# A change to a kernel

A Trainium2 kernel in raw Bass. Each change is traced through the code before it is run; then its result is given, and at the end why.

## The inputs

The reference program's inputs, by name, type and shape:

~~~text
x: float32 [32, 64, 128]
ctx_1024: float32 [32, 64, 128]
fside_BxSx3_0: float32 [32, 64, 3]
L0_attn_gain: float32 []
L0_attn_w_q: float32 [128, 128]
L0_attn_w_k: float32 [128, 128]
L0_attn_w_v: float32 [128, 128]
L0_attn_w_o: float32 [128, 128]
L0_xattn_Wq: float32 [128, 128]
L0_xattn_bq: float32 [128]
L0_xattn_Wk: float32 [128, 128]
L0_xattn_bk: float32 [128]
L0_xattn_Wv: float32 [128, 128]
L0_xattn_bv: float32 [128]
L0_xattn_Wo: float32 [128, 128]
L0_xattn_bo: float32 [128]
L0_ffn_w_gate: int32 [384, 128]
L0_ffn_w_up: int32 [384, 128]
L0_ffn_w_down: int32 [128, 384]
L1_attn_w_q: float32 [128, 128]
L1_attn_s_q: float32 []
L1_attn_b_q: float32 [128]
L1_attn_w_k: float32 [128, 128]
L1_attn_s_k: float32 []
L1_attn_b_k: float32 [128]
L1_attn_w_v: float32 [128, 128]
L1_attn_s_v: float32 []
L1_attn_b_v: float32 [128]
L1_attn_w_o: float32 [128, 128]
L1_attn_s_o: float32 []
L1_attn_b_o: float32 [128]
L1_xattn_Wq: float32 [128, 128]
L1_xattn_bq: float32 [128]
L1_xattn_Wk: float32 [128, 128]
L1_xattn_bk: float32 [128]
L1_xattn_Wv: float32 [128, 128]
L1_xattn_bv: float32 [128]
L1_xattn_Wo: float32 [128, 128]
L1_xattn_bo: float32 [128]
L1_xattn_P: float32 [16, 16]
L1_ffn_w_gate: float32 [384, 128]
L1_ffn_w_up: float32 [384, 128]
L1_ffn_w_down: float32 [128, 384]
L2_attn_w_attn: float32 [128, 384]
L2_attn_w_proj: float32 [128, 128]
L2_xattn_ln_m_g: float32 [128]
L2_xattn_ln_m_b: float32 [128]
L2_xattn_ln_l_g: float32 [128]
L2_xattn_ln_l_b: float32 [128]
L2_xattn_Wq: float32 [128, 1024]
L2_xattn_Wkv: float32 [128, 2048]
L2_xattn_Wout: float32 [1024, 128]
L2_ffn_base_w: float32 [128, 128]
L2_ffn_base_b: float32 [128]
L2_ffn_lora_A: float32 [8, 128, 16]
L2_ffn_lora_B: float32 [8, 16, 128]
L2_ffn_router_w: float32 [8, 128]
L2_ffn_router_b: float32 [8]
L3_attn_Wq: float32 [128, 128]
L3_attn_Wk: float32 [128, 128]
L3_attn_Wv: float32 [128, 128]
L3_attn_conv_q: float32 [128, 4]
L3_attn_conv_k: float32 [128, 4]
L3_attn_conv_v: float32 [128, 4]
L3_attn_Wb: float32 [128, 4]
L3_attn_fir_s: float32 [128, 3]
L3_attn_fir_m: float32 [128, 15]
L3_attn_fir_l: float32 [128, 64]
L3_attn_gW1: float32 [2688, 256]
L3_attn_gb1: float32 [256]
L3_attn_gW2: float32 [256, 20]
L3_attn_gb2: float32 [20]
L3_attn_log_tau: float32 [4]
L3_attn_eps_logit: float32 [4, 5]
L3_attn_norm_w: float32 [32]
L3_attn_Wo: float32 [128, 128]
L3_xattn_Wq: float32 [128, 128]
L3_xattn_bq: float32 [128]
L3_xattn_Wk: float32 [128, 128]
L3_xattn_bk: float32 [128]
L3_xattn_Wv: float32 [128, 128]
L3_xattn_bv: float32 [128]
L3_xattn_Wo: float32 [128, 128]
L3_xattn_bo: float32 [128]
L3_ffn_router_w: float32 [128, 8]
L3_ffn_w1: float32 [8, 128, 128]
L3_ffn_w2: float32 [8, 128, 128]
L3_ffn_shared_gate_up: float32 [128, 256]
L3_ffn_shared_down: float32 [128, 128]
L3_ffn_shared_gate_w: float32 [128, 1]
~~~

## The kernel

This version passes the check below. Parts that the changes do not touch are left out, as marked.

~~~python
from contextlib import ExitStack
import numpy as np
import concourse.bass as bass
from concourse import mybir
ALU = mybir.AluOpType
ACT = mybir.ActivationFunctionType
AX = mybir.AxisListType.X
F32 = mybir.dt.float32
I32 = mybir.dt.int32
P = 128
SEQ = 64
B = 32
NTOK = B * SEQ
NT = NTOK // P
NS = 2
TS = 2
ST = TS * P
SQ = ST // SEQ
NITER = NT // (NS * TS)
H, HD = 16, 8
GR = 4
# ... lines 22 to 31 left out
def constants():
# ... lines 33 to 43 left out
    c["low1"] = (i32 == j32 + 1) & (i32 % 2 == 1)
    c["first_half"] = ((i // 32) % 2 == 0)
    c["ident32"] = (i % 32 == np.arange(32)[None, :])
# ... lines 47 to 52 stand in the diff
    c["sin_sel"] = np.pad(np.where(rows == d % 4, np.where(d < 4, -1.0, 1.0), 0.0), ((0, P - 8), (0, 0)))
    c["cos_sel"] = np.pad((rows - 4 == d % 4) * 1.0, ((0, P - 8), (0, 0)))
    k = np.arange(156)[None, :]
# ... lines 56 to 65 left out
    at, n = {}, 0
    for name, w in widths:
        at[name] = (n, w)
# ... lines 69 to 71 left out
A_W = [("L0a_gain", 1)] + [(f"L0x_{n}", w) for n, w in (("Wq", P), ("Wk", P), ("Wv", P), ("Wo", P), ("bq", 1),
# ... lines 73 to 75 left out
      [(f"L1x_{n}", w) for n, w in (("Wq", P), ("Wk", P), ("Wv", P), ("Wo", P), ("bq", 1), ("bk", 1), ("bv", 1),
       ("bo", P), ("P", H))]
RAW_W = [("L0a_w", 4 * P), ("L1f_w", 9 * P)]
# ... lines 79 to 90 stand in the diff
CW, NCW = offsets(C_W)
class Line:
    def __init__(self, sem, label, known):
        self.sem, self.label, self.known, self.made, self.n = sem, label, known, {}, 0
    def up(self, name=None):
        self.n += 1
        if name:
            assert name not in self.made, name
            self.made[name] = self.n
        return self.sem, 1
    def at(self, name):
        return self.sem, self.known.get((self.label, name), 1)
    def now(self):
        return self.sem, self.n
class Stream:
    def __init__(self, sems, label, known):
        self.pe, self.act, self.dve, self.pool = (Line(s, (label, n), known) for n, s in enumerate(sems))
# ... lines 108 to 110 left out
def bc(ap, axis, n):
    u = ap.unsqueeze(axis)
    shape = list(u.shape)
    shape[axis] = n
    return u.to_broadcast(shape)
def take_turns(programs):
    left = list(programs)
    steps = 0
    while left:
        for p in list(left):
            if next(p, "end") == "end":
# ... lines 122 to 128 stand in the diff
            return es.enter_context(nc.sbuf_tensor(name, shape, dt))
        def sem(name):
            return es.enter_context(nc.semaphore(name))
        X = sb("X", [P, NT, P])
        CT = sb("CT", [P, NTOK])
        CN = sb("CN", [P, NTOK])
# ... lines 135 to 144 stand in the diff
        MASKS = sb("MASKS", [P, 24])
        SM = sb("SM", [P, 64])
        PR5 = sb("PR5", [P, 44])
        PS = [es.enter_context(nc.psum_tensor(f"PS{s}", [P, 4, 512], F32)) for s in range(NS)]
        T, A, V, G, S = nc.tensor, nc.scalar, nc.vector, nc.gpsimd, nc.sync
        engine_names = ("pe", "act", "dve", "pool")
        main = Stream([sem(f"{e}_main") for e in engine_names], "main", known)
        streams = [Stream([sem(f"{e}_stream{s}") for e in engine_names], s, known)
                   for s in range(NS)]
        for s, st in enumerate(streams):
# ... lines 155 to 172 left out
        th = sb("th", [P, NT, 4])
# ... lines 174 to 178 left out
        def cc(name):
            o, w = CONST[name]
            return CC[:, o:o + w]
        def wa(name):
            o, w = AW[name]
            return WA[:, o:o + w]
        def wc(name):
            o, w = CW[name]
            return WC[:, o:o + w]
        ident = cc("ident")
        flat = AR[:, :, :].rearrange("p s n -> p (s n)")
        raw = flat[:, 0:NRAW]
        intw = flat[:, NRAW:NRAW + 9 * P].bitcast(I32)
        ctok = flat[:, 4096:4096 + NTOK].rearrange("p (t d) -> p t d", d=P)
        cnt = flat[:, 4096 + NTOK:4096 + 2 * NTOK].rearrange("p (t d) -> p t d", d=P)
        stat = flat[:, 8704:8704 + NSTAT]
        fs = flat[:, 14336:14336 + NT * 3].rearrange("p (t c) -> p t c", c=3)
        w4 = raw[:, 0:4 * P].rearrange("p (w d) -> p w d", d=P)
        sq4 = flat[:, 14464:14464 + 4 * P].rearrange("p (w d) -> p w d", d=P)
# ... lines 198 to 211 stand in the diff
        S.dma_start(WC[:, :], cw_d).then_inc(wc_there, 16)
        every = [main, *streams]
        names = {}
        def all_done():
            lines = [line for st in every for line in st.lines if line.n]
            for eng in (T, A, V, G, S):
                for line in lines:
                    eng.wait_ge(line.sem, line.n)
            sems = [line.sem.num for st in every for line in st.lines]
# ... lines 221 to 226 left out
        def vector_prologue():
            v, a, g = main.dve, main.act, main.pool
            V.wait_ge(ctx_there, 16)
# ... lines 230 to 232 left out
            for t in range(NT):
                V.bn_aggr(mv2[:, t, :], bn6[:, t, :]).then_inc(*v.up("ctx.var" if t == NT - 1 else None))
            V.memset(SM[:, :], 0.0).then_inc(*v.up())
            V.wait_ge(raw_there, 16)
            V.tensor_reduce(s9[:, :], w9, AX, ALU.max, apply_absolute_value=True).then_inc(*v.up())
# ... lines 238 to 402 left out
        def scalar_norm(st, k):
            yield
            A.wait_ge(*st.pe.at(f"{k}.xt"))
            A.copy(st.xt[:, :], st.ps[:, 0, 0:ST]).then_inc(*st.act.up(f"{k}.xt"))
            yield
# ... lines 408 to 414 left out
        def scalar_values(st, k, bank):
            A.wait_ge(*st.pe.at(f"{k}.values"))
            for g in range(2):
                rows = slice(64 * g, 64 * g + 64)
# ... lines 419 to 450 left out
        def tensor_weigh(st, k, AT, line, ready):
# ... lines 452 to 455 left out
            for r in range(GR):
                T.wait_ge(*line.at(f"{ready}{r}"))
                for h in range(2):
                    for q in range(SQ):
                        o = (r * SQ + q) * P + SEQ * h
                        rows = slice(64 * (q % 2), 64 * (q % 2) + 64)
# ... lines 462 to 490 left out
        def tensor_attention(st, k, w, src, mix=False, rope=False):
# ... lines 492 to 518 left out
            else:
# ... lines 520 to 523 left out
                for q in range(SQ):
                    for r in range(GR):
                        rows = slice(32 * r, 32 * r + 32)
# ... lines 527 to 540 left out
        def scalar_attention(st, k, w, masks=None, mix=None, rope=False, scale_v=1.0):
# ... lines 542 to 545 left out
            if mix is not None:
# ... lines 547 to 551 left out
                for g in range(H):
                    if g % 8 >= 5:
                        A.activation(qp[:, :, g, :], qf.rearrange("p (q t) -> p q t", q=SQ), ACT.Copy,
                                     scale=mix[:, g:g + 1]).then_inc(*a.up(f"{k}.qp{g}"))
            else:
                km = ar[:, 2 * ST:4 * ST].rearrange("p (q h t) -> p q h t", q=SQ, h=2)
                if rope:
# ... lines 559 to 562 left out
                    for n, (dst, mask) in enumerate(((qm, "parity"), (km, "pair"))):
                        A.activation(dst[:, :, 1, :], rq[:, 0, n, :].rearrange("p (q t) -> p q t", q=SQ), ACT.Copy,
                                     scale=cc(mask)[:, 1:2]).then_inc(*a.up(f"{k}.operands" if n else None))
                else:
                    for h in range(2):
                        o = masks + 4 + 2 * h
                        A.activation(km[:, :, h, :], ps[:, 2, 0:ST].rearrange("p (q t) -> p q t", q=SQ), ACT.Identity,
                                     scale=MASKS[:, o:o + 1], bias=MASKS[:, o + 1:o + 2]).then_inc(*a.up())
# ... lines 571 to 582 left out
        def vector_attention(st, k, w, masks=None, mix=None, rope=None, scale_o=1.0):
# ... lines 584 to 634 left out
        def tensor_l0_attention(st):
# ... lines 636 to 638 left out
            vt, mm = ar[:, 1024:1024 + ST], ar[:, 2048:2560]
# ... lines 640 to 649 left out
            for q in range(SQ):
                rows = slice(SEQ * (q % 2), SEQ * (q % 2) + SEQ)
# ... lines 652 to 662 left out
            for q in range(SQ):
                rows = slice(SEQ * (q % 2), SEQ * (q % 2) + SEQ)
# ... lines 665 to 813 left out
        def vector_part_a(st, i):
# ... lines 815 to 827 left out
            V.tensor_reduce(st.sc[:, 4:5], st.xt[:, :], AX, ALU.max, apply_absolute_value=True).then_inc(*v.up())
# ... lines 829 to 840 left out
        V.memset(SM[:, :], 0.0).then_inc(*main.dve.up())
        all_done()
        with nc.Fori(0, NITER) as i:
            steps = [take_turns([part(st, i) for st in streams])
# ... lines 845 to 850 stand in the diff
        TH = [flat[:, 13312 + 1536 * n:14848 + 1536 * n].rearrange("p (k n) -> p k n", k=3) for n in range(2)]
        NC = 4
        CH = NTOK // NC
        XY = mybir.AxisListType.XY
        bank = [PS[n // 4][:, n % 4, :] for n in range(8)]
        def chunk(t, c):
            return t[:, :, c * CH:(c + 1) * CH]
        def tensor_scale(name, col, after=None):
            p, v = main.pe, main.dve
            if after:
                T.wait_ge(*v.at(f"{after}.scale"))
            T.wait_ge(*v.at(f"{name}.most"))
            T.transpose(bank[7][0:1, 0:P], col, ident).then_inc(*p.up(f"{name}.row"))
            T.wait_ge(*v.at(f"{name}.top"))
            T.matmul(bank[7][:, P:P + 1], lhsT=cc("one_row")[0:1, :], rhs=top[:, :], start=True, stop=True).then_inc(
                *p.up(f"{name}.top"))
        def vector_scale(name, dst, factor=None):
            p, v = main.pe, main.dve
            V.wait_ge(*p.at(f"{name}.row"))
            V.tensor_reduce(top[:, :], bank[7][0:1, 0:P], AX, ALU.max).then_inc(*v.up(f"{name}.top"))
# ... lines 871 to 893 left out
            tensor_scale("up", AM[:, 9:10])
# ... lines 895 to 951 left out
        def vector_l1_ffn():
# ... lines 953 to 1008 left out
            V.tensor_scalar(CN[:, :], CN[:, :], wc("L2x_mg"), wc("L2x_mb"), ALU.mult, ALU.add).then_inc(*v.up())
# ... lines 1010 to 1018 left out
        def scalar_prepare_c():
            a = main.act
            A.wait_ge(wc_there, 16)
            A.activation(PR5[:, 4:24], wc("L3a_eps"), ACT.Tanh, scale=0.5).then_inc(*a.up("paths.tanh"))
            A.activation(SM[:, 0:4], wc("L3a_tau"), ACT.Abs).then_inc(*a.up())
            A.wait_ge(*a.now())
            A.activation(SM[:, 0:4], SM[:, 0:4], ACT.Exp, scale=-1.0).then_inc(*a.up())
            A.wait_ge(*a.now())
            A.activation(SM[:, 0:4], SM[:, 0:4], ACT.Ln, bias=1.0).then_inc(*a.up("paths.log"))
        def vector_prepare_c():
            a, v, ta = main.act, main.dve, SM[:, 0:4]
            V.wait_ge(*a.at("paths.log"))
            V.scalar_tensor_tensor(ta, wc("L3a_tau"), 0.0, ta, ALU.max, ALU.add).then_inc(*v.up())
            V.tensor_scalar(PR5[:, 4:24], PR5[:, 4:24], 0.1, 0.1, ALU.mult, ALU.add).then_inc(*v.up())
            V.wait_ge(*v.now())
            V.tensor_scalar(ta, ta, 0.5, None, ALU.add).then_inc(*v.up())
            V.tensor_reduce(PR5[:, 28:32], PR5[:, 4:24].rearrange("p (h c) -> p h c", c=5), AX, ALU.add).then_inc(*v.up())
# ... lines 1036 to 1044 stand in the diff
        def tensor_l2_attention(st):
            k, ps, ar = "L2a", st.ps, st.ar
            w = wc("L2a_w")
            dst = ar[:, 1024:2048].rearrange("p (k q h t) -> p k q h t", k=2, q=SQ, h=2)
            yield from tensor_norm(st, k)
            T.wait_ge(*st.act.at(f"{k}.xt"))
# ... lines 1051 to 1058 left out
            for q in range(SQ):
                for r in range(GR):
                    rows = slice(32 * r, 32 * r + 32)
# ... lines 1062 to 1073 left out
        def scalar_l2_attention(st):
            k, ps, ar, a = "L2a", st.ps, st.ar, st.act
            lo, f = ar[:, 0:512], ar[:, 512:1024]
# ... lines 1077 to 1082 left out
            for h in range(2):
                A.activation(dst[:, 1, :, h, :], f[:, ST:2 * ST].rearrange("p (q t) -> p q t", q=SQ), ACT.Copy,
                             scale=cc("pair")[:, h:h + 1]).then_inc(*a.up(f"{k}.keys" if h else None))
# ... lines 1086 to 1091 left out
        def vector_l2_attention(st):
            k, ps, ar, v = "L2a", st.ps, st.ar, st.dve
            lo, f = ar[:, 0:512], ar[:, 512:1024]
# ... lines 1095 to 1127 left out
        def tensor_l2_cross(st):
# ... lines 1129 to 1139 left out
            for half in range(TS):
                k = f"L2x{half}"
                q0 = 2 * half
                kvt = st.kvt[:, q0:q0 + 2, :]
# ... lines 1144 to 1199 left out
        def scalar_l2_cross(st):
# ... lines 1201 to 1206 left out
            A.activation(st.kvt[:, :, SEQ:KV2], ps[:, 0, 0:ST].rearrange("p (q t) -> p q t", q=SQ), ACT.Identity,
                         scale=wc("L2x_lg"), bias=wc("L2x_lb")).then_inc(*a.up("L2x.latents"))
# ... lines 1209 to 1301 left out
                V.tensor_tensor(ties, ties, bc(cc("before").rearrange("p (e j) -> p e j", e=NE), 1, TS),
                                ALU.mult).then_inc(*v.up())
# ... lines 1304 to 1307 left out
        def tensor_l2_ffn(st):
            k, ps, ar = "L2f", st.ps, st.ar
            ws = ar[:, 0:ST].rearrange("p (j n) -> p j n", j=TS)
            wt = ar[:, ST:2 * ST]
# ... lines 1312 to 1342 left out
        def vector_l2_ffn(st):
# ... lines 1344 to 1363 left out
            V.tensor_reduce(mx, lg, AX, ALU.add).then_inc(*v.up())
# ... lines 1365 to 1369 left out
            V.tensor_tensor(lg, lg, bc(mx, 2, NE), ALU.mult).then_inc(*v.up())
# ... lines 1371 to 1381 left out
        def pool_l2_ffn(st):
            k = "L2f"
            yield from pool_norm(st, k)
            G.tensor_tensor(st.xb[:, :, :], st.x[:, :, :], bc(wc("L2f_bb"), 1, TS), ALU.add).then_inc(
# ... lines 1386 to 1403 stand in the diff
                    return ar[:, D0 + base + 256 * k:D0 + base + 256 * k + 256].rearrange("p (n k) -> p n k", k=32)
                self.gram, self.g32 = blocks(0, 1280), blocks(1, 1280)
# ... lines 1406 to 1414 left out
        def tensor_l3_attention(st):
            k, ps, sc, d = "L3a", st.ps, st.sc, Delta(st)
            p, a, v = st.pe, st.act, st.dve
            def products(name, bank, lhs, rhs, pair=0):
                for n in range(8):
                    for b, rows in enumerate(d.quarters):
                        src = d.quarters[b ^ pair]
                        m = T.matmul(ps[rows, bank, n * 32:(n + 1) * 32], lhsT=lhs[src, n, :], rhs=rhs(src, n),
                                     start=True, stop=True)
# ... lines 1424 to 1436 stand in the diff
                for j in range(TS):
                    m = T.matmul(ps[:, 2, 16 + (n * TS + j) * 4:16 + (n * TS + j) * 4 + 4],
# ... lines 1439 to 1450 stand in the diff
                        t0, t1 = j * P + 32 * b, j * P + 32 * (b ^ 1 if b % 2 == 0 else b)
                        for o, t in ((0, t0), (64, t1)):
                            T.matmul(ps[rows, h, o + j * 32:o + j * 32 + 32], lhsT=d.k_t[feats, t0:t0 + 32],
                                     rhs=d.k_t[feats, t:t + 32], start=True, stop=True)
# ... lines 1455 to 1463 left out
            T.wait_ge(*a.at(f"{k}.g32"))
            for n in range(1, 5):
# ... lines 1466 to 1471 stand in the diff
                else:
# ... lines 1473 to 1478 stand in the diff
            products(f"{k}.z", 1, d.g32, lambda src, n: d.yv[src, n, :], pair=1)
            yield
            T.wait_ge(*v.at(f"{k}.z"))
            products(f"{k}.w", 2, d.ttc, lambda src, n: d.zv[src, n, :])
            yield
            T.wait_ge(*v.at(f"{k}.w"))
            for n in range(8):
                for g in range(2):
                    rows = slice(64 * g, 64 * g + 64)
                    m = T.matmul(ps[rows, 0, n * 32:(n + 1) * 32], lhsT=d.lt[rows, n, :], rhs=d.wv[rows, n, :],
# ... lines 1489 to 1499 stand in the diff
                m = T.transpose(ps[0:80, 0, j * P:(j + 1) * P], sc[:, 320 + 80 * j:400 + 80 * j], ident)
            m.then_inc(*p.up(f"{k}.moments"))
            yield
            T.wait_ge(*a.at(f"{k}.moments"))
# ... lines 1504 to 1523 left out
            for j in range(TS):
                m = T.matmul(ps[:, 3, ST + j * P:ST + (j + 1) * P], lhsT=st.ot[:, j * P:(j + 1) * P], rhs=wc("L3a_Wo"),
                             start=True, stop=True)
            m.then_inc(*p.up(f"{k}.out"))
            yield
# ... lines 1529 to 1557 stand in the diff
                   ps[:, :, 0:64].rearrange("p h (j k) -> p h j k", j=TS)).then_inc(*a.up(f"{k}.gc"))
            A.activation(d.g32.rearrange("p (h j) k -> p h j k", h=4),
# ... lines 1560 to 1573 stand in the diff
            yield
            A.wait_ge(*p.at(f"{k}.hidden"))
            for c in range(2):
                A.activation(d.hg[:, c * ST:(c + 1) * ST], ps[:, 1, c * ST:(c + 1) * ST], ACT.Gelu,
                             bias=wc("L3a_gb1")[:, c:c + 1]).then_inc(*a.up(f"{k}.gelu" if c else None))
# ... lines 1579 to 1584 left out
            A.square(d.sq2, d.o).then_inc(*a.up(f"{k}.mixed_squares"))
            A.wait_ge(*p.at(f"{k}.mixture_t"))
            A.copy(st.ot[:, :], ps[:, 3, 0:ST]).then_inc(*a.up(f"{k}.mixture_t"))
            yield
            yield
# ... lines 1590 to 1641 stand in the diff
                            bc(bc(cc("within"), 1, TS), 1, 4), ALU.mult).then_inc(*v.up(f"{k}.local"))
            dd8 = bc(sc[:, 48:56], 2, 32)
            V.tensor_tensor(d.pc, d.gram, bc(cc("low1"), 1, 8), ALU.mult).then_inc(*v.up())
            V.wait_ge(*v.now())
            V.tensor_tensor(d.pc, d.pc, dd8, ALU.mult).then_inc(*v.up())
            V.wait_ge(*v.now())
            V.tensor_tensor(d.tc, bc(cc("ident32"), 1, 8), d.pc, ALU.subtract).then_inc(*v.up())
# ... lines 1649 to 1660 stand in the diff
                    V.wait_ge(*v.now())
                    V.transpose(d.ttc, d.tc).then_inc(*v.up(f"{k}.inverse{n}"))
# ... lines 1663 to 1695 stand in the diff
            vector_rsqrt(v, sc[:, 112:152], raw3[:, 1, :], sc[:, 152:192])
            V.wait_ge(*v.now())
            V.tensor_tensor(stt[:, :, 3], raw3[:, 1, :], sc[:, 112:152], ALU.mult).then_inc(*v.up(f"{k}.moments"))
# ... lines 1699 to 1710 left out
            V.tensor_tensor(lg4, lg4, bc(bc(PR5[:, 0:4], 2, 5), 1, TS), ALU.mult).then_inc(*v.up())
            V.wait_ge(*v.now())
            V.tensor_reduce(mx, lh, AX, ALU.max).then_inc(*v.up())
            V.wait_ge(*v.now())
            V.tensor_tensor(lh, lh, bc(mx, 2, 5), ALU.subtract).then_inc(*v.up(f"{k}.below"))
            yield
            V.wait_ge(*a.at(f"{k}.exps"))
            V.tensor_reduce(mx, lh, AX, ALU.add).then_inc(*v.up())
# ... lines 1719 to 1725 left out
            V.tensor_tensor(lg, lg, bc(PR5[:, 4:24], 1, TS), ALU.add).then_inc(*v.up())
            V.wait_ge(*v.now())
            for j in range(TS):
# ... lines 1729 to 1734 left out
                V.tensor_reduce(d.o[:, j * P:(j + 1) * P], prj.rearrange("p (c n) -> p n c", c=5), AX, ALU.add).then_inc(
# ... lines 1736 to 1738 left out
            V.tensor_reduce(mx, d.sq2.rearrange("p (n d) -> p n d", d=32), AX, ALU.add).then_inc(*v.up())
# ... lines 1740 to 1743 left out
            V.tensor_tensor(oh, oh, bc(sc[:, 112:120], 2, 32), ALU.mult).then_inc(*v.up())
            V.wait_ge(*v.now())
            V.tensor_tensor(oh, oh, bc(wc("L3a_nw"), 1, 8), ALU.mult).then_inc(*v.up(f"{k}.mixture"))
# ... lines 1747 to 1749 left out
                            ALU.add).then_inc(*v.up())
            yield
# ... lines 1752 to 1763 stand in the diff
                G.tensor_tensor(d.up[n], d.gram, bc(cc(f"up{2 ** n}"), 1, 8), ALU.mult).then_inc(*g.up(f"{k}.up{n}"))
            for _ in range(15):
                yield
        def tensor_l3_ffn(st):
# ... lines 1768 to 1770 left out
            T.wait_ge(*st.act.at(f"{k}.xt"))
# ... lines 1772 to 1817 left out
        def vector_l3_ffn(st):
# ... lines 1819 to 1826 left out
            th, hs, he, t4 = ar[:, 0:ST], ar[:, ST:2 * ST], ar[:, 1024:2048], ar[:, 2048:3072]
# ... lines 1828 to 1923 left out
def kernel(**inputs):
# ... lines 1925 to 1928 left out
    def rows(vec):
        return np.broadcast_to(np.reshape(vec, (1, -1)), (P, np.size(vec)))
    def col(vec):
        return np.reshape(vec, (P, 1))
    def chunks(a):
        return a.reshape(-1, P, a.shape[1]).transpose(1, 0, 2).reshape(P, -1)
# ... lines 1935 to 1938 left out
        return np.ascontiguousarray(np.concatenate(parts, axis=1))
    aw = {"L0a_gain": rows(t["L0_attn_gain"])}
    for n, src in (("L0x", "L0_xattn"), ("L1x", "L1_xattn"), ("L3x", "L3_xattn")):
# ... lines 1942 to 1949 left out
    raw = {"L0a_w": np.concatenate([t[f"L0_attn_w_{m}"] for m in "qkvo"], axis=1),
           "L1f_w": np.concatenate([chunks(t["L1_ffn_w_up"]), chunks(t["L1_ffn_w_gate"]), t["L1_ffn_w_down"]], axis=1)}
    intw = np.ascontiguousarray(np.concatenate(
        [t["L0_ffn_w_gate"].T, t["L0_ffn_w_up"].T, chunks(t["L0_ffn_w_down"].T)], axis=1))
    swap = np.arange(P) ^ 4
    cw = dict(aw)
# ... lines 1956 to 1960 left out
    cw["L2x_Wq"], cw["L2x_Wkv"], cw["L2x_Wo"] = t["L2_xattn_Wq"], t["L2_xattn_Wkv"], chunks(t["L2_xattn_Wout"])
    cw["L2f_in"] = np.concatenate([t["L2_ffn_lora_A"].transpose(1, 0, 2).reshape(P, P), t["L2_ffn_router_w"].T], axis=1)
    cw["L2f_base"], cw["L2f_B"] = t["L2_ffn_base_w"].T, t["L2_ffn_lora_B"].reshape(P, P)
    cw["L2f_bb"], cw["L2f_rb"] = rows(t["L2_ffn_base_b"]), rows(t["L2_ffn_router_b"])
# ... lines 1965 to 1972 stand in the diff
    cw["L3a_gb2"], cw["L3a_tau"], cw["L3a_eps"] = rows(a3["gb2"]), rows(a3["log_tau"]), rows(a3["eps_logit"])
    cw["L3a_nw"] = rows(a3["norm_w"])
# ... lines 1975 to 1978 left out
    cw["L3f_gu"], cw["L3f_down"] = f3["shared_gate_up"], f3["shared_down"]
    arrays = {
        "in_x": t["x"].reshape(NTOK, P), "in_ctx": t["ctx_1024"].reshape(NTOK, P),
# ... lines 1982 to 1988 stand in the diff
        nc = bacc.Bacc("TRN2", target_bir_lowering=False, num_devices=1)
        aps = [nc.dram_tensor(n, a.shape, mybir.dt.from_np(a.dtype), kind="ExternalInput").ap() for n, a in arrays.items()]
        out = nc.dram_tensor("out_0", (NTOK, P), F32, kind="ExternalOutput").ap()
        known = decoder(nc, *aps, out, known)
    r = run(nc, [arrays], core_ids=[0])
    return r.results[0]["out_0"].reshape(B, SEQ, P)
~~~

## The check

Each version is built for the chip and then run in the instruction-level simulator with its race detector on. The run must end, and the outputs must be finite and agree with the reference within bounds. A version can fail by a data race, a semaphore race, a deadlock, NaN or inf, wrong values, a read of memory that it has not written, or a refusal by the build. The simulator fills memory that was never written with NaN and refuses most reads of bytes that still belong to an earlier tile. The race detector takes semaphore waits and drains, with what follows from them, as order. Queue order serves between TensorE's matmuls and transposes, except in the row-tile case below; on another engine it does not order a compute instruction's write after an earlier compute instruction's read, whatever the distance. It also counts as data races, when nothing orders them, two engines on one PSUM bank and 32-partition quadrant, reads included; two matmuls from different row tiles of one tiling mode into one bank and quadrant; and two Pool instructions in which different Q7 cores both read or both write the same 16 partitions, the cores being counted from each operand's start partition. A wait on an engine's compute instruction covers its earlier compute instructions. Most reads of SBUF or PSUM bytes last written under another tensor's name are refused, padding included.

## Change 1, to the kernel above

~~~diff
--- before.py
+++ after.py
@@ -47,6 +47,8 @@
     c["head_bias"] = np.where(i // HD == j // HD, 0.0, -1e30)
     c["parity"] = ((i // HD) % 2 == np.arange(2)[None, :])
     c["pair"] = ((i // (2 * HD)) % 2 == np.arange(2)[None, :])
+    j64 = np.arange(64)[None, :]
+    c["short_sum"] = (i % 32 == j64 % 32) & ((i // 32 == 3) == (j64 // 32 == 0))
     c["headsel"] = (i // 32 == np.arange(4)[None, :])
     d = np.arange(P) % HD
     rows = np.arange(8)[:, None]
@@ -79,12 +81,14 @@
 C_W = [("L2a_w", 3 * P), ("L2a_Wo", P), ("L2x_mg", 1), ("L2x_mb", 1), ("L2x_lg", 1), ("L2x_lb", 1),
        ("L2x_Wq", 1024), ("L2x_Wkv", 2048), ("L2x_Wo", 1024),
        ("L2f_in", P + NE), ("L2f_base", P), ("L2f_B", P), ("L2f_bb", P), ("L2f_rb", NE),
-       ("L3a_w", 3 * P), ("L3a_Wb", 4), ("L3a_conv", 12), ("L3a_fir", 82), ("L3a_gW1", 256), ("L3a_gb1", 2),
+       ("L3a_w", 3 * P), ("L3a_Wb", 4), ("L3a_cw", 12 * P), ("L3a_gW1", 256), ("L3a_gb1", 2),
        ("L3a_gW2", 40), ("L3a_gb2", 20), ("L3a_tau", 4), ("L3a_eps", 20), ("L3a_nw", 32), ("L3a_Wo", P),
        ("L3x_Wq", P), ("L3x_Wk", P), ("L3x_Wv", P), ("L3x_Wo", P), ("L3x_bq", 1), ("L3x_bk", 1), ("L3x_bv", 1),
        ("L3x_bo", P), ("L3x_Wqp", P), ("L3x_Wkp", P), ("L3x_bqp", 1), ("L3x_bkp", 1),
        ("L3f_in", NE + 1), ("L3f_w1", NE * P), ("L3f_w2", NE * P), ("L3f_gu", 2 * P), ("L3f_down", P)]
 NSTAT = 20 * 256
+FILTERS = ((3, 0), (15, 3), (64, 18))
+NFD = 82 * 32
 CONST, NCONST = offsets(CONST_W)
 AW, NAW = offsets(A_W)
 RAW, NRAW = offsets(RAW_W)
@@ -122,7 +126,7 @@
                 left.remove(p)
         steps += 1
     return steps
-def decoder(nc, x, ctx_in, coords, const_d, aw_d, raw_d, intw_d, cw_d, stat_d, out, known):
+def decoder(nc, x, ctx_in, coords, const_d, aw_d, raw_d, intw_d, cw_d, stat_d, fd_d, out, known):
     es = ExitStack()
     with es:
         def sb(name, shape, dt=F32):
@@ -135,10 +139,11 @@
         ROT = sb("ROT", [P, 2, NTOK])
         XT = ROT[:, 0, :]
         CC = sb("CC", [P, NCONST])
-        WA = sb("WA", [P, NAW])
+        PA = sb("PA", [P, NAW + 13 * P])
+        WA, FD = PA[:, 0:NAW], PA[:, 0:NFD]
+        L0A = PA[:, NAW:NAW + 4 * P].rearrange("p (w d) -> p w d", d=P)
+        L0F = PA[:, NAW + 4 * P:NAW + 13 * P].rearrange("p (w d) -> p w d", d=P)
         WC = sb("WC", [P, NCW])
-        L0A = sb("L0A", [P, 4, P])
-        L0F = sb("L0F", [P, 9, P])
         L1F = sb("L1F", [P, 9, P])
         G1S = sb("G1S", [P, 256])
         AR = sb("AR", [P, NS, ARENA])
@@ -198,14 +203,14 @@
         w9 = raw[:, 4 * P:13 * P].rearrange("p (b k) -> p b k", k=32)
         q9 = flat[:, 15104:15104 + 9 * P].rearrange("p (b k) -> p b k", k=32)
         assert NRAW + 9 * P <= 4096
-        ctx_there, cc_there, raw_there, intw_there, wa_there, fs_there, x_there, stat_there, wc_there = (
-            sem(f"{n}_there") for n in ("ctx", "const", "raw", "intw", "wa", "coords", "x", "stat", "wc"))
+        ctx_there, cc_there, raw_there, intw_there, wa_there, fs_there, x_there, stat_there, wc_there, fd_there = (
+            sem(f"{n}_there") for n in ("ctx", "const", "raw", "intw", "wa", "coords", "x", "stat", "wc", "fd"))
         out_written = sem("out_written")
         S.dma_start(ctok, ctx_in.rearrange("(t p) d -> p t d", p=P)).then_inc(ctx_there, 16)
         S.dma_start(CC[:, :], const_d).then_inc(cc_there, 16)
         S.dma_start(raw, raw_d).then_inc(raw_there, 16)
         S.dma_start(intw, intw_d).then_inc(intw_there, 16)
-        S.dma_start(WA[:, :], aw_d).then_inc(wa_there, 16)
+        S.dma_start(WA, aw_d).then_inc(wa_there, 16)
         S.dma_start(fs, coords.rearrange("(t p) c -> p t c", p=P)).then_inc(fs_there, 16)
         S.dma_start(X[:, :, :], x.rearrange("(t p) d -> p t d", p=P)).then_inc(x_there, 16)
         S.dma_start(stat, stat_d).then_inc(stat_there, 16)
@@ -845,6 +850,7 @@
                      for part in (tensor_part_a, scalar_part_a, vector_part_a, pool_part_a)]
             assert len(set(steps)) == 1, steps
             all_done()
+        S.dma_start(FD, fd_d).then_inc(fd_there, 16)
         U = flat[:, 0:6144].rearrange("p (k n) -> p k n", k=3)
         Gt = flat[:, 6144:12288].rearrange("p (k n) -> p k n", k=3)
         XQ = [flat[:, 12288 + 512 * n:12800 + 512 * n] for n in range(2)]
@@ -1036,9 +1042,15 @@
             V.wait_ge(*v.now())
             V.reciprocal(PR5[:, 0:4], ta).then_inc(*v.up())
             V.tensor_scalar(PR5[:, 24:28], PR5[:, 28:32], -1.0, 1.0, ALU.mult, ALU.add).then_inc(*v.up())
+        def pool_prepare_c():
+            G.wait_ge(wc_there, 16)
+            for n in range(3):
+                w4c = wc("L3a_cw")[:, 4 * n * P:4 * (n + 1) * P].rearrange("p (k c) -> p k c", k=4)
+                G.tensor_tensor(w4c, w4c, bc(wc("L3a_w")[:, n * P:(n + 1) * P], 1, 4), ALU.mult).then_inc(*main.pool.up())
         tensor_l1_ffn()
         scalar_l1_ffn()
         scalar_prepare_c()
+        pool_prepare_c()
         vector_l1_ffn()
         vector_prepare_c()
         all_done()
@@ -1386,18 +1398,19 @@
                 *st.pool.up(f"{k}.xb"))
             for _ in range(3):
                 yield
-        FILTERS = ((3, 0), (15, 3), (64, 18))
-        TAPS = [(tap, n) for tap in range(64) for n in range(3) if tap < FILTERS[n][0]]
         class Delta:
             def __init__(self, st):
                 ar, sc, ps, D0 = st.ar, st.sc, st.ps, 3072
-                self.s3, self.fir = ar[:, 0:768], ar[:, 768:1536]
-                self.q_t, self.k_t, self.v_t = (ar[:, k * ST:(k + 1) * ST] for k in range(3))
+                self.s3 = ar[:, 0:768]
+                self.q_t, self.k_t = (ar[:, k * ST:(k + 1) * ST] for k in range(2))
+                self.xtp = st.kvt[:, :, 0:SEQ + 3]
+                self.fir = [ar[:, o:o + 512] for o in (D0 + 2560, D0 + 3072, D0 + 3584, 768)]
+                self.early_squares = ar[:, D0 + 2560:D0 + 3584]
                 self.paths = ar[:, 1536:2816].rearrange("p (j c n) -> p j c n", j=TS, c=5)
                 self.bv = ar[:, 2816:3072].rearrange("p (j n) -> p j n", j=TS)
-                self.cb = ar[:, D0:D0 + 804].rearrange("p (n t) -> p n t", t=SEQ + 3)
                 self.acc, self.th = ar[:, D0 + 804:D0 + 1572], ar[:, D0 + 1572:D0 + 2340]
                 self.vp = ar[:, D0 + 5120:D0 + 5120 + SQ * 127].rearrange("p (q t) -> p q t", q=SQ)
+                self.v_t = self.vp[:, :, 63:127]
                 self.beta, self.dd, self.br = (sc[:, o:o + 8].rearrange("p (h j) -> p h j", j=TS) for o in (8, 48, 56))
                 self.ss, self.rr = (sc[:, o:o + 16].rearrange("p (k h j) -> p k h j", k=2, j=TS) for o in (16, 32))
                 def blocks(k, base):
@@ -1424,13 +1437,19 @@
                 m.then_inc(*p.up(name))
             yield from tensor_norm(st, k)
             T.wait_ge(*a.at(f"{k}.xt"))
+            T.wait_ge(*st.pool.at(f"{k}.padded"))
             for n in range(3):
-                T.matmul(ps[:, n // 2, (n % 2) * ST:(n % 2 + 1) * ST], lhsT=wc("L3a_w")[:, n * P:(n + 1) * P],
-                         rhs=st.xt[:, :], start=True, stop=True)
+                for tap in range(4):
+                    o = (4 * n + tap) * P
+                    m = T.matmul(ps[:, n // 2, (n % 2) * ST:(n % 2 + 1) * ST], lhsT=wc("L3a_cw")[:, o:o + P],
+                                 rhs=d.xtp[:, :, tap:tap + SEQ], start=(tap == 0), stop=(tap == 3))
+                if n:
+                    m.then_inc(*p.up(f"{k}.{'qkv'[n]}"))
+            T.wait_ge(*a.at(f"{k}.xt_tokens"))
             for j in range(TS):
                 m = T.matmul(ps[:, 2, j * 4:j * 4 + 4], lhsT=st.xt[:, j * P:(j + 1) * P], rhs=wc("L3a_Wb"),
                              start=True, stop=True)
-            m.then_inc(*p.up(f"{k}.qkv"))
+            m.then_inc(*p.up(f"{k}.beta"))
             yield
             T.wait_ge(*a.at(f"{k}.squares"))
             for n in range(2):
@@ -1439,12 +1458,31 @@
                                  lhsT=d.acc[:, n * ST + j * P:n * ST + (j + 1) * P], rhs=cc("headsel"),
                                  start=True, stop=True)
             m.then_inc(*p.up(f"{k}.norms"))
-            for j in range(TS):
-                m = T.transpose(ps[:, 3, j * P:(j + 1) * P], d.v_t[:, j * P:(j + 1) * P], ident)
+            T.wait_ge(*v.at(f"{k}.twice_v"))
+            for j in range(TS):
+                m = T.transpose(ps[:, 3, j * P:(j + 1) * P], d.s3[:, 512 + j * P:512 + (j + 1) * P], ident)
             m.then_inc(*p.up(f"{k}.v_tokens"))
-            yield
-            T.wait_ge(*a.at(f"{k}.path4"))
-            T.wait_ge(*v.at(f"{k}.bv"))
+            T.wait_ge(fd_there, 16)
+            T.wait_ge(*a.at(f"{k}.v"))
+            T.wait_ge(*v.at(f"{k}.norms"))
+            T.wait_ge(*a.at(f"{k}.path_v"))
+            def tap_blocks(n, tap, c, o, first, last):
+                K, at = FILTERS[n]
+                for r, rows in enumerate(d.quarters):
+                    mm = T.matmul(ps[32 * c:32 * c + 32, r, o:o + ST], lhsT=FD[rows, (at + tap) * 32:(at + tap) * 32 + 32],
+                                  rhs=d.vp[rows, :, 64 - K + tap:128 - K + tap], start=first, stop=last)
+                return mm
+            for g in range(16):
+                for c in range(4):
+                    tap_blocks(2, 4 * g + c, c, 0, g == 0, g == 15)
+            for g in range(5):
+                for c in range(3):
+                    m = tap_blocks(1, 3 * g + c, c, ST, g == 0, g == 4)
+                if g < 3:
+                    tap_blocks(0, g, 3, ST, g == 0, g == 2)
+            m.then_inc(*p.up(f"{k}.fir"))
+            yield
+            T.wait_ge(*a.at(f"{k}.fir3"))
             for j in range(TS):
                 for h, feats in enumerate(d.quarters):
                     for b, rows in enumerate(d.quarters):
@@ -1466,6 +1504,16 @@
                 T.wait_ge(*st.pool.at(f"{k}.up{n}"))
                 T.wait_ge(*v.at(f"{k}.inverse{n - 1}"))
                 products(f"{k}.up{n}", 0, d.up[n], lambda src, n: d.tc[src, n, :])
+                if n == 1:
+                    for j in range(TS):
+                        short = ps[:, 3 - j, ST * j:ST * j + ST].rearrange("p (f n) -> p f n", f=2)
+                        for r in range(GR):
+                            T.matmul(short[:, :, 32 * r:32 * r + 32], lhsT=d.fir[r][:, ST + j * P:ST + (j + 1) * P],
+                                     rhs=cc("short_sum"), start=True, stop=True)
+                            o = ST + j * P + 32 * r
+                            m = T.matmul(ps[:, 3, o:o + 32], lhsT=d.fir[r][:, j * P:(j + 1) * P], rhs=cc("ident32"),
+                                         start=True, stop=True)
+                    m.then_inc(*p.up(f"{k}.filtered"))
                 T.wait_ge(*v.at(f"{k}.scaled{n}"))
                 if n < 4:
                     products(f"{k}.step{n}", 1, d.ttc, lambda src, n: d.pc[src, n, :])
@@ -1473,6 +1521,7 @@
                     products(f"{k}.step{n}", 2, d.pc, lambda src, n: d.ttc[src, n, :])
                 yield
             T.wait_ge(*v.at(f"{k}.inverse4"))
+            T.wait_ge(*v.at(f"{k}.bv"))
             products(f"{k}.y", 0, d.ttc, lambda src, n: d.bv[src, n % TS, 32 * (n // TS):32 * (n // TS) + 32])
             yield
             T.wait_ge(*v.at(f"{k}.y"))
@@ -1489,11 +1538,6 @@
                                  start=True, stop=True)
             m.then_inc(*p.up(f"{k}.delta"))
             yield
-            T.wait_ge(*v.at(f"{k}.path3"))
-            for j in range(TS):
-                for n in range(3):
-                    m = T.transpose(ps[:, j, n * P:(n + 1) * P], d.fir[:, n * ST + j * P:n * ST + (j + 1) * P], ident)
-            m.then_inc(*p.up(f"{k}.filtered"))
             yield
             T.wait_ge(*v.at(f"{k}.moments"))
             for j in range(TS):
@@ -1529,29 +1573,33 @@
         def scalar_l3_attention(st):
             k, ps, sc, d = "L3a", st.ps, st.sc, Delta(st)
             p, a, v, g = st.pe, st.act, st.dve, st.pool
-            yield from scalar_norm(st, k)
-            A.wait_ge(*p.at(f"{k}.qkv"))
+            yield
+            A.wait_ge(*p.at(f"{k}.xt"))
+            A.copy(d.xtp[:, :, 3:SEQ + 3], ps[:, 0, 0:ST].rearrange("p (q t) -> p q t", q=SQ)).then_inc(*a.up(f"{k}.xt"))
+            A.wait_ge(*a.now())
+            A.copy(st.xt[:, :].rearrange("p (q t) -> p q t", q=SQ), d.xtp[:, :, 3:SEQ + 3]).then_inc(
+                *a.up(f"{k}.xt_tokens"))
+            yield
+            A.wait_ge(*p.at(f"{k}.k"))
+            A.activation(d.th[:, 0:512], ps[:, 0, :], ACT.Tanh, scale=0.5).then_inc(*a.up(f"{k}.tanh_qk"))
+            A.wait_ge(*p.at(f"{k}.v"))
+            A.activation(d.th[:, 512:768], ps[:, 1, 0:ST], ACT.Tanh, scale=0.5).then_inc(*a.up(f"{k}.tanh_v"))
+            A.wait_ge(*p.at(f"{k}.beta"))
             A.activation(d.beta.rearrange("p h j -> p j h"), ps[:, 2, 0:8].rearrange("p (j h) -> p j h", h=4), ACT.Tanh,
                          scale=0.5).then_inc(*a.up(f"{k}.beta"))
+            yield
+            A.wait_ge(*v.at(f"{k}.twice_qk"))
+            A.square(d.acc[:, 0:512], d.s3[:, 0:512]).then_inc(*a.up(f"{k}.squares"))
+            A.wait_ge(*v.at(f"{k}.twice_v"))
             A.wait_ge(*g.at(f"{k}.padded"))
-            A.copy(d.cb[:, 0:8, 3:SEQ + 3], ps[:, 0, :].rearrange("p (n t) -> p n t", t=SEQ)).then_inc(*a.up())
-            A.copy(d.cb[:, 8:12, 3:SEQ + 3], ps[:, 1, 0:ST].rearrange("p (n t) -> p n t", t=SEQ)).then_inc(
-                *a.up(f"{k}.projected"))
-            A.wait_ge(*a.now())
-            for n in range(3):
-                A.activation(d.acc[:, n * ST:(n + 1) * ST].rearrange("p (q t) -> p q t", q=SQ),
-                             d.cb[:, 4 * n:4 * n + 4, 0:SEQ], ACT.Copy, scale=wc("L3a_conv")[:, 4 * n:4 * n + 1]).then_inc(
-                    *a.up(f"{k}.tap{n}"))
-            A.wait_ge(*v.at(f"{k}.convolved"))
-            A.activation(d.th, d.acc, ACT.Tanh, scale=0.5).then_inc(*a.up(f"{k}.tanh"))
-            yield
-            A.wait_ge(*v.at(f"{k}.twice_silu"))
-            A.activation(d.s3, d.s3, ACT.Copy, scale=0.5).then_inc(*a.up(f"{k}.silu"))
-            A.wait_ge(*a.now())
-            A.square(d.acc[:, 0:512], d.s3[:, 0:512]).then_inc(*a.up(f"{k}.squares"))
+            A.activation(d.v_t, d.s3[:, 512:768].rearrange("p (q t) -> p q t", q=SQ), ACT.Copy, scale=0.5).then_inc(
+                *a.up(f"{k}.v"))
             A.wait_ge(*p.at(f"{k}.v_tokens"))
-            for j in range(TS):
-                A.copy(d.paths[:, j, 4, :], ps[:, 3, j * P:(j + 1) * P]).then_inc(*a.up(f"{k}.path4" if j else None))
+            A.activation(d.paths[:, :, 3, :], ps[:, 3, 0:ST].rearrange("p (j n) -> p j n", j=TS), ACT.Copy,
+                         scale=0.5).then_inc(*a.up(f"{k}.path_v"))
+            A.wait_ge(*p.at(f"{k}.fir"))
+            for r in range(GR):
+                A.copy(d.fir[r], ps[:, r, :]).then_inc(*a.up(f"{k}.fir{r}"))
             yield
             A.wait_ge(*p.at(f"{k}.grams"))
             A.copy(d.gram.rearrange("p (h j) k -> p h j k", h=4),
@@ -1560,14 +1608,20 @@
                          ps[:, :, 64:128].rearrange("p h (j k) -> p h j k", j=TS), ACT.Copy,
                          scale=cc("first_half")).then_inc(*a.up(f"{k}.g32"))
             yield
-            for _ in range(8):
-                yield
             A.wait_ge(*p.at(f"{k}.filtered"))
-            for j in range(TS):
-                A.copy(d.paths[:, j, 0:3, :], ps[:, j, 0:3 * P].rearrange("p (c n) -> p c n", c=3)).then_inc(
-                    *a.up(f"{k}.paths{j}"))
+            A.copy(d.paths[:, 0, 0:3, :], ps[:, 3, 0:3 * P].rearrange("p (f n) -> p f n", f=3)).then_inc(*a.up())
+            A.copy(d.paths[:, 1, 2, :], ps[:, 3, 3 * P:4 * P]).then_inc(*a.up())
+            A.copy(d.paths[:, 1, 0:2, :], ps[:, 2, ST:2 * ST].rearrange("p (f n) -> p f n", f=2)).then_inc(
+                *a.up(f"{k}.filtered"))
             A.wait_ge(*a.now())
-            A.square(d.pr, st.ar[:, 1536:2816]).then_inc(*a.up(f"{k}.path_squares"))
+            A.square(d.early_squares.rearrange("p (j n) -> p j n", j=TS), d.paths[:, :, 0:4, :].rearrange(
+                "p j c n -> p j (c n)")).then_inc(*a.up(f"{k}.early_squares"))
+            yield
+            for _ in range(7):
+                yield
+            A.wait_ge(*v.at(f"{k}.path_delta"))
+            A.square(d.pr[:, 0:ST].rearrange("p (j n) -> p j n", j=TS), d.paths[:, :, 4, :]).then_inc(
+                *a.up(f"{k}.path_squares"))
             yield
             A.wait_ge(*p.at(f"{k}.moments"))
             A.copy(d.sT, ps[0:80, 0, 0:ST]).then_inc(*a.up(f"{k}.moments"))
@@ -1590,52 +1644,32 @@
         def vector_l3_attention(st):
             k, ps, sc, d = "L3a", st.ps, st.sc, Delta(st)
             p, a, v, g = st.pe, st.act, st.dve, st.pool
-            at_tap = [0, 0, 0]
-            def taps(lo, hi):
-                V.wait_ge(*g.at(f"{k}.v_padded"))
-                for tap, n in TAPS[lo:hi]:
-                    K, o = FILTERS[n]
-                    f4 = d.fir[:, n * ST:(n + 1) * ST].rearrange("p (q t) -> p q t", q=SQ)
-                    src = d.vp[:, :, 64 - K + tap:128 - K + tap]
-                    wt = wc("L3a_fir")[:, o + tap:o + tap + 1]
-                    if tap == 0:
-                        V.tensor_scalar(f4, src, wt, None, ALU.mult).then_inc(*v.up())
-                    else:
-                        V.wait_ge(v.sem, at_tap[n])
-                        V.scalar_tensor_tensor(f4, src, wt, f4, ALU.mult, ALU.add).then_inc(*v.up())
-                    at_tap[n] = v.n
             yield from vector_norm(st, k)
+            V.wait_ge(*a.at(f"{k}.tanh_qk"))
+            V.scalar_tensor_tensor(d.s3[:, 0:512], d.th[:, 0:512], 1.0, ps[:, 0, :], ALU.add, ALU.mult).then_inc(
+                *v.up(f"{k}.twice_qk"))
+            V.wait_ge(*a.at(f"{k}.tanh_v"))
+            V.scalar_tensor_tensor(d.s3[:, 512:768], d.th[:, 512:768], 1.0, ps[:, 1, 0:ST], ALU.add, ALU.mult).then_inc(
+                *v.up(f"{k}.twice_v"))
+            yield
             V.wait_ge(*a.at(f"{k}.beta"))
             V.tensor_scalar(d.beta, d.beta, 0.5, 0.5, ALU.mult, ALU.add).then_inc(*v.up())
-            V.wait_ge(*a.at(f"{k}.projected"))
-            for n in range(3):
-                o4 = d.acc[:, n * ST:(n + 1) * ST].rearrange("p (q t) -> p q t", q=SQ)
-                V.wait_ge(*a.at(f"{k}.tap{n}"))
-                for tap in range(1, 4):
-                    if tap > 1:
-                        V.wait_ge(*v.now())
-                    V.scalar_tensor_tensor(o4, d.cb[:, 4 * n:4 * n + 4, tap:tap + SEQ],
-                                           wc("L3a_conv")[:, 4 * n + tap:4 * n + tap + 1], o4, ALU.mult,
-                                           ALU.add).then_inc(*v.up(f"{k}.convolved" if n == 2 and tap == 3 else None))
-            yield
-            V.wait_ge(*a.at(f"{k}.tanh"))
-            V.scalar_tensor_tensor(d.s3, d.th, 1.0, d.acc, ALU.add, ALU.mult).then_inc(*v.up(f"{k}.twice_silu"))
             V.wait_ge(*p.at(f"{k}.norms"))
             V.tensor_scalar(d.ss.rearrange("p k h j -> p k j h"), ps[:, 2, 16:32].rearrange("p (k j h) -> p k j h", k=2, h=4),
-                            1e-6, None, ALU.add).then_inc(*v.up())
+                            4e-6, None, ALU.add).then_inc(*v.up(f"{k}.norms"))
+            V.wait_ge(*v.now())
             vector_rsqrt(v, sc[:, 32:48], sc[:, 16:32], sc[:, 256:272])
             V.reciprocal(d.dd, d.ss[:, 1, :, :]).then_inc(*v.up())
             V.wait_ge(*v.now())
             V.tensor_tensor(d.dd, d.dd, d.beta, ALU.mult).then_inc(*v.up())
             V.tensor_tensor(d.br, d.rr[:, 1, :, :], d.beta, ALU.mult).then_inc(*v.up())
             V.wait_ge(*v.now())
-            V.wait_ge(*a.at(f"{k}.path4"))
+            V.wait_ge(*a.at(f"{k}.path_v"))
             for j in range(TS):
                 V.tensor_tensor(d.bv[:, j, :].rearrange("p (h d) -> p h d", h=4),
-                                ps[:, 3, j * P:(j + 1) * P].rearrange("p (h d) -> p h d", h=4), bc(d.br[:, :, j], 2, 32),
+                                d.paths[:, j, 3, :].rearrange("p (h d) -> p h d", h=4), bc(d.br[:, :, j], 2, 32),
                                 ALU.mult).then_inc(*v.up(f"{k}.bv" if j else None))
             yield
-            taps(0, 6)
             V.wait_ge(*a.at(f"{k}.g32"))
             V.tensor_tensor(d.lt.rearrange("p (h j) k -> p h j k", h=4),
                             ps[:, :, 128:256].rearrange("p h (j k) -> p h j k", j=TS),
@@ -1649,12 +1683,25 @@
             V.wait_ge(*v.now())
             V.transpose(d.ttc, d.tc).then_inc(*v.up(f"{k}.inverse0"))
             yield
-            done = 6
+            stt = sc[:, 320:480].rearrange("p (n s) -> p n s", s=4)
+            raw3 = sc[:, 480:600].rearrange("p (s n) -> p s n", s=3)
+            def moments(s_, c, src, **kw):
+                V.tensor_reduce(raw3[:, s_, :].rearrange("p (j n) -> p j n", j=TS)[:, :, 4 * c.start:4 * c.stop],
+                                src, AX, ALU.add, **kw).then_inc(*v.up())
+            def path_heads(c):
+                return d.paths[:, :, c, :].rearrange("p j c (h d) -> p j (c h) d", d=32)
+            early, late = slice(0, 4), slice(4, 5)
             for n in range(1, 5):
                 V.wait_ge(*p.at(f"{k}.up{n}"))
                 V.tensor_tensor(d.pc, d.bank[0], dd8, ALU.mult).then_inc(*v.up(f"{k}.scaled{n}"))
-                taps(done, done + 10)
-                done += 10
+                if n == 2:
+                    V.wait_ge(*a.at(f"{k}.filtered"))
+                    moments(0, early, path_heads(early))
+                elif n == 3:
+                    moments(2, early, path_heads(early), apply_absolute_value=True)
+                elif n == 4:
+                    V.wait_ge(*a.at(f"{k}.early_squares"))
+                    moments(1, early, d.early_squares.rearrange("p (j n d) -> p j n d", j=TS, d=32))
                 V.wait_ge(*p.at(f"{k}.step{n}"))
                 if n < 4:
                     V.tensor_tensor(d.tc, d.tc, d.bank[1], ALU.subtract).then_inc(*v.up())
@@ -1663,33 +1710,26 @@
                 else:
                     V.tensor_tensor(d.ttc, d.ttc, d.bank[2], ALU.subtract).then_inc(*v.up(f"{k}.inverse4"))
                 yield
-            taps(done, done + 10)
             V.wait_ge(*p.at(f"{k}.y"))
             V.tensor_copy(d.yv, d.bank[0]).then_inc(*v.up(f"{k}.y"))
             yield
-            taps(done + 10, done + 18)
             V.wait_ge(*p.at(f"{k}.z"))
             V.tensor_tensor(d.zv, d.bank[1], dd8, ALU.mult).then_inc(*v.up(f"{k}.z"))
             yield
-            taps(done + 18, done + 26)
             V.wait_ge(*p.at(f"{k}.w"))
             V.tensor_tensor(d.wv, d.yv, d.bank[2], ALU.subtract).then_inc(*v.up(f"{k}.w"))
             yield
-            taps(done + 26, len(TAPS))
             V.wait_ge(*p.at(f"{k}.delta"))
             for j in range(TS):
-                V.tensor_tensor(d.paths[:, j, 3, :].rearrange("p (h d) -> p h d", h=4),
+                V.tensor_tensor(d.paths[:, j, 4, :].rearrange("p (h d) -> p h d", h=4),
                                 ps[:, 0, 0:256].rearrange("p (h j d) -> p h j d", h=4, j=TS)[:, :, j, :],
-                                bc(d.rr[:, 0, :, j], 2, 32), ALU.mult).then_inc(*v.up(f"{k}.path3" if j else None))
-            yield
-            stt = sc[:, 320:480].rearrange("p (n s) -> p n s", s=4)
-            raw3 = sc[:, 480:600].rearrange("p (s n) -> p s n", s=3)
-            V.wait_ge(*a.at(f"{k}.paths1"))
-            V.wait_ge(*v.now())
-            V.tensor_reduce(raw3[:, 0, :], d.p4, AX, ALU.add).then_inc(*v.up())
-            V.tensor_reduce(raw3[:, 2, :], d.p4, AX, ALU.add, apply_absolute_value=True).then_inc(*v.up())
+                                bc(d.rr[:, 0, :, j], 2, 32), ALU.mult).then_inc(*v.up(f"{k}.path_delta" if j else None))
+            yield
+            V.wait_ge(*v.now())
+            moments(0, late, path_heads(late))
+            moments(2, late, path_heads(late), apply_absolute_value=True)
             V.wait_ge(*a.at(f"{k}.path_squares"))
-            V.tensor_reduce(raw3[:, 1, :], d.pr.rearrange("p (n d) -> p n d", d=32), AX, ALU.add).then_inc(*v.up())
+            moments(1, late, d.pr[:, 0:ST].rearrange("p (j n d) -> p j n d", j=TS, d=32))
             V.wait_ge(*v.now())
             for s in range(3):
                 V.tensor_scalar(stt[:, :, s], raw3[:, s, :], 1.0 / 32, None, ALU.mult).then_inc(*v.up())
@@ -1752,12 +1792,10 @@
         def pool_l3_attention(st):
             k, d, g = "L3a", Delta(st), st.pool
             G.wait_ge(*st.dve.at("L2f.x"))
-            G.memset(d.cb[:, :, 0:3], 0.0).then_inc(*g.up())
+            G.memset(d.xtp[:, :, 0:3], 0.0).then_inc(*g.up())
             G.memset(d.vp[:, :, 0:63], 0.0).then_inc(*g.up(f"{k}.padded"))
             yield from pool_norm(st, k)
             yield
-            G.wait_ge(*st.act.at(f"{k}.silu"))
-            G.tensor_copy(d.vp[:, :, 63:127], d.v_t.rearrange("p (q t) -> p q t", q=SQ)).then_inc(*g.up(f"{k}.v_padded"))
             yield
             G.wait_ge(*st.act.at(f"{k}.gc"))
             for n in range(1, 5):
@@ -1965,8 +2003,14 @@
     a3 = {n[len("L3_attn_"):]: v for n, v in t.items() if n.startswith("L3_attn_")}
     cw["L3a_w"] = np.concatenate([a3["Wq"], a3["Wk"], a3["Wv"]], axis=1)
     cw["L3a_Wb"], cw["L3a_Wo"] = a3["Wb"], a3["Wo"]
-    cw["L3a_conv"] = np.concatenate([a3["conv_q"], a3["conv_k"], a3["conv_v"]], axis=1)
-    cw["L3a_fir"] = np.concatenate([a3["fir_s"], a3["fir_m"], a3["fir_l"]], axis=1)
+    cw["L3a_cw"] = rows(np.stack([a3[f"conv_{n}"].T for n in "qkv"]))
+    fir = np.concatenate([a3["fir_s"], a3["fir_m"], a3["fir_l"]], axis=1)
+    fd = np.zeros((P, fir.shape[1], 32), np.float32)
+    fd[np.arange(P), :, np.arange(P) % 32] = fir
+    path = [0, 1, 2, 4, 3]
+    gates = a3["gW1"][P:].reshape(5, -1, 256)[path].reshape(-1, 256)
+    a3["gW2"] = a3["gW2"].reshape(256, 4, 5)[:, :, path].reshape(256, 20)
+    a3["gb2"], a3["eps_logit"] = (a3[n].reshape(4, 5)[:, path] for n in ("gb2", "eps_logit"))
     cw["L3a_gW1"] = a3["gW1"][0:P]
     cw["L3a_gb1"] = a3["gb1"].reshape(2, P).T
     cw["L3a_gW2"] = chunks(a3["gW2"])
@@ -1982,7 +2026,7 @@
         "in_coords": t["fside_BxSx3_0"].reshape(NTOK, 3),
         "in_const": np.ascontiguousarray(np.concatenate(list(constants().values()), axis=1)),
         "in_aw": pack(aw, A_W), "in_raw": pack(raw, RAW_W), "in_intw": intw, "in_cw": pack(cw, C_W),
-        "in_stat": np.ascontiguousarray(chunks(a3["gW1"][P:])),
+        "in_stat": np.ascontiguousarray(chunks(gates)), "in_fd": fd.reshape(P, NFD),
     }
     known = {}
     for _ in range(2):
~~~

### Trace

1. Hunks in order.
- constants: adds `short_sum`, [128,64].
- C_W: `L3a_conv` (12) and `L3a_fir` (82) become `L3a_cw` (1536). Globals `FILTERS` and `NFD` = 82*32 = 2624 are added.
- decoder: takes `fd_d`. `PA` [P, NAW+1664] holds `WA`, `L0A`, `L0F`, and later `FD` over columns 0:2624.
- Semaphore `fd_there`; `S.dma_start(FD, fd_d)` after part A.
- `pool_prepare_c` scales `L3a_cw` in place.
- `Delta`: `xtp` lies in `st.kvt`, `fir` becomes four 512-wide slices, `v_t` lies in `vp`, `early_squares` covers fir[0:2].
- Tensor: conv as 12 matmuls, FIR as 32x32 tiles, `filtered` in round n=1.
- Scalar, vector, pool: tanh from PSUM, copies, early moments, no tap loops.
- Host: `L3a_cw`, `fd`, path order [0,1,2,4,3].

2. Space and shapes. WC grows by 1536-94 = 1442 floats, 5768 bytes, and CC by 256 bytes. `PA` replaces WA+L0A+L0F with the same total. NAW and the full SBUF sum are left out, so no total can be formed. FD needs NAW+1664 >= 2624, so NAW >= 960; the eight 128-wide L0x and L1x matrices alone give 1024. FD fits.

3. Does the FD load overwrite live bytes? It comes after `with nc.Fori(0, NITER)`, whose body ends in `all_done()`, and that list of engines includes `S`. S has therefore waited on every line that reads WA, L0A or L0F in part A. All views belong to one tensor, so no read goes under another name. Whether a left-out later line calls `wa(` cannot be seen; C_W carries the L2 and L3 weights. The reader has `T.wait_ge(fd_there, 16)`, the full DMA increment.

4. `pool_prepare_c` waits `wc_there` 16. For n=0 it writes columns 0:512, n=1 512:1024, n=2 1024:1536, so the three do not overlap. All operands start at partition 0 in SBUF, so core ranges match. The `all_done()` that follows covers `main.pool`. The host stacks three (4,128) arrays, giving index (n, tap, channel), which matches `o = (4 * n + tap) * P`.

5. Conv input. Pool zeroes `xtp[:, :, 0:3]` after `L2f.x`; Scalar writes 3:67 after `xt`. T waits both `xt` and `padded`. Tap 3 reads 3:67 (the current token), tap 0 reads 0:64, as `cb` did. Could L2x still be reading kvt? `L2f.x` follows the L2x results through the stream, so the memset comes later. `st.xt` is copied after `A.wait_ge(*a.now())`, and T waits `xt_tokens` before the beta matmuls.

6. Conv banks. q takes bank 0 columns 0:256, k 256:512, v bank 1, beta bank 2. k's start clears q's bits only after q's group has stopped. Scalar reads bank 0 after `k` while T writes bank 1: different banks. Vector reads bank 0 after `tanh_qk` and bank 1 after `tanh_v`. T's `norms` writes bank 2 after `squares`, which Scalar issues after its `beta` read; the wait covers it.

7. FIR entry. Every bank is overwritten. Readers since the conv: bank 0 Scalar `tanh_qk` and Vector `twice_qk`, bank 1 Scalar `tanh_v` and Vector `twice_v`, bank 2 Scalar `beta` and Vector `norms`, bank 3 `path_v`. T waits `a.v`, `v.norms`, `a.path_v`; earlier reads on each engine are covered.

8. FIR by hand. Long filter: K=64, at=18. First trip g=0,c=0: tap 0, FD columns 576:608, vp 0:64, start. Middle g=8,c=1: tap 33, vp 33:97. Last g=15,c=3: tap 63, block 81, FD up to 2624, vp 63:127, stop. Filter 1: taps 0 to 14, blocks 3 to 17. Filter 0: taps 0 to 2 in quadrant 3, vp 61:125 up to 63:127. Row tile r always writes bank r, so no two row tiles meet in a bank. The four groups open at once in a bank occupy different quadrants, and the PSUM page says those are independent. The start at column 256 comes only after the long groups ended. `m` is the last issued matmul, and every column of each bank is written before `A.copy(d.fir[r], ps[:, r, :])`.

9. Fold. `ident32` sums the four quadrants for the long filter; `short_sum` picks i//32==3 for its first 32 columns (filter 0) and the other three for the rest (filter 1). j=0: bank 3 columns 0:256; j=1: bank 2 columns 256:512; long: bank 3 256:384 and 384:512. Scalar's copies read exactly those ranges.

10. Are banks 2 and 3 free in round n=1? They held grams, read by Scalar `gc`/`g32` and Vector `lt`. T has waited `g32` and `inverse0`, after `lt`. Rounds 1 to 3 otherwise use banks 0 and 1. Bank 2 is rewritten at n=4, after `inverse3`; Vector waited `a.filtered` in n=2, before that. Closed.

11. Removed waits. `path4` and `bv` stood before the grams. The bank readers are now covered by `fir3` and step 7, and `bv` reads `paths` in SBUF. T's wait on `bv` moves to before `y`.

12. Scaling. q and k stay doubled: the sums are four times larger and `4e-6` is four times the old epsilon, so rr halves and dd quarters. Gram times dd, and delta times rr, keep their values. v is halved in both `v_t` and path 3. Delta moves to path 4, v to 3; gates, gW2, gb2 and eps take the same permutation. The row order inside gW1 is not visible; the five-major reshape agrees with the (c h) order of raw3.

13. Arena. fir[3] at 768:1280 lies in the old fir. fir[0:3] lie at D0+2560 to D0+4096, past th's end at D0+2340 and before vp at D0+5120. The remaining blocks are left out, so an overlap there cannot be tested. `early_squares` overwrites fir[0:2] only after `filtered`, when T has read them. Early moments fill raw3 columns 0:16 per j, late ones 16:20; Vector waits `a.filtered` and `a.early_squares` first.

14. Turns and cycles. Scalar yields, through path_squares: before 2+1+1+1+8+1 = 14, after 2+1+1+1+1+7+1 = 14. Tensor, vector and pool keep their counts. In the FIR turn the order is squares, norms, v.norms; v_tokens, path_v, fir, fir3: no cycle. Vector's wait on `a.filtered` sits a turn later than T's increment.

15. Weighing. No fault is established by the printed lines. The riskiest new access is the FIR write over all four banks, closed by `T.wait_ge(*v.at(f"{k}.norms"))` and `T.wait_ge(*a.at(f"{k}.path_v"))`. What remains is unseen arena layout and total space. The forecast is that the version passes.

Verdict before the run: it passes the check (chance of passing: 77 in 100).

### Result

The version passed the check. It also gave the right result on a Trainium2 chip.

## Why change 1 passed

A near version failed with a data race:

~~~text
PsumBankConflict: PSUM bank conflict (core 0): PE WRITE(PS0) and the earlier Activation READ(PS0) both use PSUM bank 0, partitions 0-31, and nothing orders them: the earlier instruction is Activation instruction #611 and engine PE is only synchronized with Activation instructions through #610.
Prior Instruction I-5202 : ACT TensorCopy out=[dt.float32@xt0_set:[[256, 128], [1, 256]]] in=[dt.float32@PS0_set:[[2048, 128], [1, 256]]]  update:S[act_stream0]++1
[cut]
~~~

From that version to this one:

~~~diff
--- before.py
+++ after.py
@@ -1577,5 +1577,7 @@
             A.wait_ge(*p.at(f"{k}.xt"))
             A.copy(d.xtp[:, :, 3:SEQ + 3], ps[:, 0, 0:ST].rearrange("p (q t) -> p q t", q=SQ)).then_inc(*a.up(f"{k}.xt"))
-            A.copy(st.xt[:, :], ps[:, 0, 0:ST]).then_inc(*a.up(f"{k}.xt_tokens"))
+            A.wait_ge(*a.now())
+            A.copy(st.xt[:, :].rearrange("p (q t) -> p q t", q=SQ), d.xtp[:, :, 3:SEQ + 3]).then_inc(
+                *a.up(f"{k}.xt_tokens"))
             yield
             A.wait_ge(*p.at(f"{k}.k"))
~~~

The first conv matmul is the easiest place to break. With `start=(tap == 0)` it writes `ps[:, n // 2, ...]`, bank 0 for q, right after Scalar has read the transposed input from bank 0. Tensor waits there only on `a.at(f"{k}.xt")` and the pool's `padded`. The `xt_tokens` wait comes later, before the beta matmuls.

So `xt` must be Scalar's last bank 0 read at that point. It is: the second copy takes `d.xtp[:, :, 3:SEQ + 3]` from SBUF, behind `A.wait_ge(*a.now())`, which orders it after the copy that writes `xtp`.

The near version read `ps[:, 0, 0:ST]` again for `st.xt`. Its message prints that copy, PS0 into xt0, as I-5202, Activation instruction #611, with PE synchronized only through #610, likely the `xt` copy. The PE instruction is cut; it is likely a q matmul.

The check's rule decides: two engines on one bank and quadrant must be ordered, reads included. The Trainium skill's PSUM page says the chip raises a collision error for such overlap. No chip run of the near version is shown. In the kernel before the change `scalar_norm` made one copy from bank 0 and signalled `xt` on it, so the same wait covered every read.

The trace in hindsight. The forecast was right. Step 5 came nearest: it noted the copy behind `A.wait_ge(*a.now())` and the `xt_tokens` wait before the beta matmuls, but never asked which bank 0 read the first conv matmul must wait for. Step 6 examined bank 0 only after that write. Step 15 chose the FIR write as the riskiest access; step 7's waits do close that one. The kvt claim in step 5 and the arena and space questions in steps 2 and 13 rested on left-out lines; for this build and run the pass settles them.

To carry over. When a PSUM evacuation is split into two copies and the next matmul waits only on the first, check that the second copy reads the SBUF result, behind a wait on the first, and no longer reads the bank.
